# A change to a kernel

A Trainium2 kernel in raw Bass. Each change is traced through the code before it is run; then its result is given, and at the end why.

## The inputs

From the reference program:

~~~python
kernel_name = 'mk_hybrid_d1_jaxref_r8_938b57'
~~~

The reference program's inputs, by name, type and shape:

~~~text
L0_attn_a_x: float32 [32, 256, 128]
L0_attn_b_W: float32 [128, 128]
L0_ffn_norm1_w: float32 [128]
L0_ffn_norm2_w: float32 [128]
L0_ffn_Wq: float32 [128, 128]
L0_ffn_Wdkv: float32 [64, 128]
L0_ffn_Wuk: float32 [128, 64]
L0_ffn_Wuv: float32 [128, 64]
L0_ffn_Wo: float32 [128, 128]
L0_ffn_ln_g: float32 [64]
L0_ffn_ln_b: float32 [64]
L0_ffn_gate_w: float32 [4, 128]
L0_ffn_gate_b: float32 [4]
L0_ffn_W1: float32 [4, 512, 128]
L0_ffn_b1: float32 [4, 512]
L0_ffn_W2: float32 [4, 128, 512]
L0_ffn_b2: float32 [4, 128]
~~~

## The kernel

This version passes the check below. Parts that the changes do not touch are left out, as marked.

~~~python
from contextlib import ExitStack
import concourse.bass as bass
from concourse import mybir
F32 = mybir.dt.float32
BF16 = mybir.dt.bfloat16
ALU = mybir.AluOpType
ACT = mybir.ActivationFunctionType
AX = mybir.AxisListType.X
B, T, D = 32, 256, 128
P = 128
TC = T // P
H, HD = 16, 8
G, V = 4, 4
NP = H // 2
QUAD = 32
TERM = 2 * HD
Q_TERMS, K_TERMS = "hhmmlh", "hmhmhl"
ROWS = len(Q_TERMS) * TERM
ALL_ROWS = ROWS + 2
LAT = 64
E, HID = 4, 512
J = HID // P
BAND = 64
# ... lines 24 to 37 stand in the diff
        "u2 out zr_t | lat | d0 u3 | q u4 | - | lat_t | k d1 | v | u5 | - | - | u6 | - | d2 | - | - | u7 | -",
        "f_t f_out | d3 | - | att_t | - | y | - | f_h | - | xm_t | - | - | n0 | - | logit | - | n1 | -"),
    "dve": (
        "out | lat | - | c0 q | - | split_q | k c1 | - | split_k | - | - | - | - | - | - | f_norm_a c2 | - | "
        "f_norm_b mask",
        "f_out | f_centre | c3 | - | - | y | - | f_split xm | - | - | - | norm_a | - | - | norm_b norm_c | "
        "route_a route_b | - | f_mask"),
    "act": (
        "r2 zr_t lat | - | r3 | - | - | lat_t r4 | - | v | - | r5 | - | r6 | - | - | - | - | - | -",
        "- | r7 | - | att_t | - | - | save_x | f_split save | f_h | xm_t | - | - | - | rn0 | - | - | rn1 | -"),
# ... lines 48 to 50 left out
    "sp": (
# ... lines 52 to 86 left out
        self.first = s if self.first_full else s - B
        self.next = s + 1 if self.next_full else s + (1 - B)
        self.core, self.post, self.experts = s - 1, s - 2, s - 3
# ... lines 90 to 118 left out
class Core:
    def __init__(self, kind, sem, banks):
        self.kind, self.causal = kind, kind == "causal"
        self.banks = banks
        if self.causal:
            self.q_units = [(0, 0, 2, P), (1, 0, 1, T), (1, 1, 1, T)]
# ... lines 125 to 134 stand in the diff
        self.masked = sem(f"{kind}_k_masked")
        self.values = sem(f"{kind}_values_ready")
        self.scores_q = sem(f"{kind}_scores_q")
# ... lines 138 to 140 left out
        self.scores_k = sem(f"{kind}_scores_k")
        self.probs = sem(f"{kind}_probs_ready")
# ... lines 143 to 147 left out
    def key_bank(self, idx):
        return self.banks[idx % len(self.banks)]
class Norm:
    def __init__(self, kind, sem):
        self.chain = sem(f"{kind}_dve_chain")
# ... lines 153 to 159 stand in the diff
            return ctx.enter_context(nc.sbuf_tensor(name, shape, dt))
        def sem(name):
            return ctx.enter_context(nc.semaphore(name))
        w_b = sb("w_b", [P, D])
        w_q, w_qr = sb("w_q", [P, D]), sb("w_qr", [P, D])
        w_dkv = sb("w_dkv", [P, LAT])
        w_uk, w_ukr, w_uv = sb("w_uk", [LAT, D]), sb("w_ukr", [LAT, D]), sb("w_uv", [LAT, D])
        w_o = sb("w_o", [P, D])
        w_gate = sb("w_gate", [P, E])
        w_1 = sb("w_1", [P, E, HID])
        w_2 = sb("w_2", [P, E, J, D])
        b_1 = sb("b_1", [P, E * J])
        b_2 = sb("b_2", [P, E, D])
        b_gate = sb("b_gate", [P, E])
# ... lines 174 to 180 stand in the diff
            return c_sb[:, a:b]
        ident = const("ident")
        x_all = sb("x_all", [P, B * T])
        x_in = sb("x_in", [P, T])
        x_res = sb("x_res", [P, T])
        x_mid = sb("x_mid", [P, T])
        z_f = sb("z_f", [P, TC, D])
        z = sb("z", [P, TC, D])
        xz_c = sb("xz_c", [P, T])
        z_old, xz_old = sb("z_old", [P, T]), sb("xz_old", [P, T])
        zr = sb("zr", [P, TC, D])
# ... lines 192 to 200 left out
        rope_a, rope_b = sb("rope_a", [P, T]), sb("rope_b", [P, T])
        mean = sb("mean", [P, 2])
        spacer = sb("spacer", [P, 1])
# ... lines 204 to 216 stand in the diff
        wt_sb = sb("wt_sb", [P, 2, T])
        rsum = sb("rsum", [P, G, TC, V])
        att_f, att_c = sb("att_f", [P, TC, H, HD]), sb("att_c", [P, TC, H, HD])
        att_t = sb("att_t", [P, T])
        y1 = sb("y1", [P, TC, D])
        sq = sb("sq", [P, TC, D])
        xm = sb("xm", [P, TC, D])
# ... lines 224 to 229 left out
        y_b = sb("y_b", [P, TC, D])
# ... lines 231 to 240 left out
        SQ, SK, WT, TR, SIDE, EX = bank[0:2], bank[2:4], bank[4], bank[5], bank[6], bank[7]
        tr_max = TR[:, 256:512].bitcast(BF16)
        f_banks, c_banks = (*SK, *SQ), tuple(SK)
        consts_loaded, masks_ready = sem("consts_loaded"), sem("causal_masks_ready")
        loaded, consts_ready, zeroed, ones_set = sem("weights_loaded"), sem("consts_ready"), sem("zeroed"), sem("ones_set")
        x_loaded, x_moved = sem("x_loaded"), sem("x_moved")
        full, causal = Core("full", sem, f_banks), Core("causal", sem, c_banks)
        f_n, c_n, b_n = Norm("full", sem), Norm("causal", sem), Norm("band", sem)
# ... lines 249 to 251 left out
        centred = sem("centred")
# ... lines 253 to 284 left out
        def _(sp):
            def stack(core, buf, n, which, sides):
                parts, q_stack, k_raw, _ = buf
                count = n * core.parts + which + 1
                for part, ready in (("h", core.high), ("m", core.mid), ("l", core.low)):
                    sp.wait_ge(ready, count)
                    for terms, dst, done, side in ((Q_TERMS, q_stack, core.stacked_q, "q"), (K_TERMS, k_raw, core.stacked_k, "k")):
                        for t, of in enumerate(terms):
                            if of == part and side in sides:
                                sp.dma_start(dst[t * TERM:(t + 1) * TERM, :, :].rearrange("r g t -> r (g t)"),
                                             parts[part][:, which, :]).then_inc(done, 16)
            def one(r):
                def step(name):
                    if name == "split_q":
                        stack(causal, c_buf, r.core, 0, "q")
# ... lines 300 to 306 stand in the diff
                        sp.wait_ge(res_done, r.s + 1)
                        if r.next_full:
                            load_x(r.next)
                        else:
                            sp.wait_ge(left, 16 * (B - 4) if r.like < B + 3 else 16 * B)
                            sp.dma_start(x_in[:], x_all[:, bass.ds(r.next * T, T)]).then_inc(x_moved, 16)
                    elif name == "keep":
                        sp.wait_ge(combined, r.experts * E + E)
                        if r.like - 3 < B:
                            sp.dma_start(x_all[:, bass.ds(r.experts * T, T)], acc_out[:]).then_inc(left, 16)
                        else:
                            sp.dma_start(out_d[bass.ds(r.experts - B, 1), :, :, :].rearrange("o p c d -> (o p) c d"),
                                         acc_out[:].rearrange("p (c d) -> p c d", c=TC)).then_inc(left, 16)
                for part in r.steps("sp"):
                    for slot in part:
                        for name in slot:
# ... lines 323 to 335 stand in the diff
            rounds(sp, one)
            sp.wait_ge(left, 16 * 2 * B)
        @block.gpsimd
        def _(pool):
            for tensor, value in ((values_f, 0.0), (values_c, 0.0), (lat_n, 0.0), (minus_half, -0.5)):
                nc.gpsimd.memset(tensor[:], value).then_inc(zeroed, 1)
            pool.wait_ge(zeroed, 4)
            for tensor in (values_f, values_c):
                nc.gpsimd.memset(tensor[:, :, :, HD:HD + 1], 1.0).then_inc(ones_set, 1)
            pool.wait_ge(ones_set, 2)
            def inverse_root(dst, src, ready, done, n):
                pool.wait_ge(ready, n + 1)
                nc.gpsimd.tensor_tensor(dst[:], src[:], minus_half[:], ALU.pow).then_inc(done, 1)
            def square(b, first=False):
                pool.wait_ge(centred, b + 1)
                if not first:
                    pool.wait_ge(head_sb, b)
                nc.gpsimd.tensor_tensor(sq_f[:], qk_f[:, 0, :], qk_f[:, 0, :], ALU.mult).then_inc(squared, 1)
# ... lines 354 to 378 left out
        def _(act):
            act.wait_ge(ones_set, 2)
            def activate(k, m, wide):
                e, u = divmod(k, 2)
                ps = up_bank(k, wide)
# ... lines 384 to 386 left out
                for i in range(2):
                    j = 2 * u + i
                    last = nc.scalar.activation(hidden[:, e % 2, j, :], ps[:, i * T:(i + 1) * T], ACT.Relu,
                                                bias=b_1[:, e * J + j:e * J + j + 1])
                last.then_inc(relu, 1)
            def copy_x(r, normed, b):
                act.wait_ge(normed, b + 1)
                if r is not None and r.has_first:
                    act.wait_ge(x_mid_a if r.first_full else x_mid_b, r.first + 1)
                nc.scalar.copy(x_res[:], x_in[:]).then_inc(res_done, 1)
# ... lines 397 to 412 stand in the diff
                def exponentials(g, u):
                    kc, i0, pairs, q0 = core.k_units[u]
                    idx = g * core.nk + u
# ... lines 416 to 421 stand in the diff
                                         ACT.Exp).then_inc(core.probs, 1)
                slot(0)
                for g in range(G):
                    slot(4 * g + 1)
                    if core.causal:
                        act.wait_ge(core.max_t, n * G + g + 1)
                        nc.scalar.copy(q_stack[ROWS:ALL_ROWS, 2 * g:2 * g + 2, :],
                                       tr_max[ROWS:ALL_ROWS, :].rearrange("p (i q) -> p i q", i=2)).then_inc(core.shift, 1)
                        if g:
                            copy_weighted(g - 1)
                        slot(4 * g + 2)
                    exponentials(g, 0)
                    exponentials(g, 1)
                    if not core.causal:
                        if g:
                            copy_weighted(g - 1)
                        slot(4 * g + 2)
                    slot(4 * g + 3)
                    for u in range(2, core.nk):
                        exponentials(g, u)
                    slot(4 * g + 4)
                copy_weighted(G - 1)
                slot(SLOTS - 1)
            def one(r):
                if r.like == 1:
                    act.wait_ge(loaded, ALL_LOADED)
                def step(name):
# ... lines 449 to 453 left out
                    elif name == "save":
# ... lines 455 to 458 left out
                        nc.scalar.copy(xz_old[:], xz_c[:]).then_inc(saved, 1)
# ... lines 460 to 462 left out
                    elif name == "lat":
                        act.wait_ge(lat_ps, r.core + 1)
                        nc.scalar.copy(lat_sb[:], SIDE[:, 0:TC * LAT]).then_inc(lat_copied, 1)
# ... lines 466 to 469 left out
                    elif name == "v":
# ... lines 471 to 474 left out
                        last.then_inc(causal.values, 1)
                    elif name == "att_t":
                        act.wait_ge(att_tps, r.post + 1)
                        nc.scalar.copy(att_t[:], SIDE[:, 0:T]).then_inc(att_tsb, 1)
# ... lines 479 to 489 left out
                    elif name == "b_t":
                        act.wait_ge(b_n.t, r.first + 1)
                        nc.scalar.copy(z_bt[:], SQ[0][:, 0:T]).then_inc(b_n.t_sb, 1)
                    elif name == "b_w":
                        act.wait_ge(t_ps, r.first + 1)
                        nc.scalar.copy(t_t[:], SQ[1][:, 0:T]).then_inc(t_sb, 1)
                    elif name == "b_soft":
                        act.wait_ge(bmax_done, r.first + 1)
                        for c in range(TC):
                            last = nc.scalar.activation(p_band[:, c, :], s_band[:, c, :], ACT.Exp, bias=nmax[:, c:c + 1],
                                                        accum_out=sum_band[:, c:c + 1])
                        last.then_inc(p_done, 1)
                    elif name == "b_pt":
                        act.wait_ge(pt_ps, r.first + 1)
                        nc.scalar.copy(pt_band[:].rearrange("p c q -> p (c q)"), SK[1][:, 0:TC * T]).then_inc(pt_sb, 1)
                first, second = r.steps("act")
                def slots(part):
                    def slot(i):
                        for name in part[i]:
# ... lines 509 to 520 stand in the diff
            copy_x(None, f_n.done, 0)
            copy_values_full(0)
            copy_shift(0, first=True)
# ... lines 524 to 540 stand in the diff
                key = chain.name
                if begin:
                    done[key] = 0
                def link(ins):
# ... lines 545 to 548 left out
                return link
            def ended(chain, per):
                assert done[chain.name] == per, (chain.name, done[chain.name], per)
            def combine(e, m, wide, first):
# ... lines 553 to 555 left out
                nc.vector.tensor_tensor(y_b[:], down_bank(e, wide)[:, 0:T].rearrange("p (c d) -> p c d", c=TC),
                                        b_2[:, e:e + 1, :].to_broadcast([P, TC, D]), ALU.add).then_inc(biased, 1)
# ... lines 558 to 567 left out
            def moments(link, src, width, ready):
                for c in range(TC):
                    last = nc.vector.bn_stats(stats[:, c, :], src[:, c * width:(c + 1) * width])
                link(last)
# ... lines 572 to 574 left out
                link(last)
                nc.vector.tensor_scalar(var_eps[:], mv[:, :, 1], LN_EPS, None, ALU.add).then_inc(ready, 1)
            def normalise(dst, src, width):
                for c in range(TC):
                    last = nc.vector.tensor_scalar(dst[:, c, 0:width], src[:, c * width:(c + 1) * width], mv[:, c, 0:1],
                                                   rstd[:, c:c + 1], ALU.subtract, ALU.mult)
                return last
# ... lines 582 to 595 stand in the diff
                parts, count = buf[0], n * core.parts + which + 1
                high, mid, low = (parts[x][:, which, :] for x in "hml")
                nc.vector.tensor_copy(high, src[:, which, :]).then_inc(core.high, 1)
                dve.wait_ge(core.high, count)
                link(nc.vector.tensor_tensor(rest[:, which, :], src[:, which, :], high, ALU.subtract))
                nc.vector.tensor_copy(mid, rest[:, which, :]).then_inc(core.mid, 1)
                dve.wait_ge(core.mid, count)
                nc.vector.tensor_tensor(low, rest[:, which, :], mid, ALU.subtract).then_inc(core.low, 1)
            def mask(core, buf, n):
                _, _, k_raw, k_stack = buf
                dve.wait_ge(core.stacked_k, n * (16 * len(K_TERMS)) + 16 * len(K_TERMS))
                for a, b in ((0, NP // G), (NP // G, NP)):
                    for v in range(2):
                        last = nc.vector.tensor_scalar(k_stack[0:ROWS, a:b, v, :], k_raw[:, a:b, :],
                                                       const("headmask")[0:ROWS, v:v + 1], None, ALU.mult)
                    last.then_inc(core.masked, 1)
            def divide(core, att, n, g):
                dve.wait_ge(core.out_t, n * G + g + 1)
                o = TR[:, 0:T].rearrange("p (c v r) -> p c v r", c=TC, r=QUAD)
                nc.vector.reciprocal(rsum[:, g, :, :], o[:, :, :, HD]).then_inc(core.recip, 1)
                dve.wait_ge(core.recip, n * G + g + 1)
                nc.vector.tensor_tensor(att[:, :, g * V:(g + 1) * V, :], o[:, :, :, 0:HD],
                                        rsum[:, g, :, :].unsqueeze(3).to_broadcast([P, TC, V, HD]), ALU.mult).then_inc(core.normed, 1)
            def attend(core, att, n, slot):
                def row_max(g, u):
                    c, i0, pairs, keys = core.q_units[u]
                    idx = g * core.nq + u
                    dve.wait_ge(core.scores_q, n * (G * core.nq) + idx + 1)
                    nc.vector.reduce_max(maxima[:, 2 * g + i0:2 * g + i0 + pairs, c, :],
                                         SQ[idx % 2][:, 0:2 * pairs * keys].rearrange("p (i v k) -> p i v k", i=pairs, k=keys),
                                         AX).then_inc(core.maxed, 1)
                if core.causal:
                    row_max(0, 0)
                    row_max(0, 1)
                slot(0)
                if core.causal:
                    row_max(0, 2)
                for g in range(G):
                    more = core.causal and g + 1 < G
                    if more:
                        row_max(g + 1, 0)
                    slot(4 * g + 1)
                    if more:
                        row_max(g + 1, 1)
                    slot(4 * g + 2)
                    slot(4 * g + 3)
                    if more:
                        for u in range(2, core.nq):
                            row_max(g + 1, u)
                    if g:
                        divide(core, att, n, g - 1)
                    slot(4 * g + 4)
                slot(SLOTS - 1)
# ... lines 649 to 655 stand in the diff
                post = chain_of(post_chain, CHAIN_POST, r.post)
                norm = chain_of(norm_chain, CHAIN_NORM, r.s)
                band = chain_of(band_chain, CHAIN_BAND, r.first)
                if r.next_full:
                    nxt = chain_of(f_n.chain, CHAIN_NEXT_FULL, r.next)
                else:
                    nxt = chain_of(b_n.chain, CHAIN_NEXT_BAND, r.next)
                def step(name):
# ... lines 664 to 687 left out
                    elif name == "f_out":
                        divide(full, att_f, r.first, G - 1)
                        dve.wait_ge(full.normed, r.first * G + G)
# ... lines 691 to 695 left out
                    elif name == "y":
# ... lines 697 to 705 left out
                        nc.vector.tensor_scalar(ms[:], sqr[:], 1.0 / D, RMS_EPS, ALU.mult, ALU.add).then_inc(y_ms, 1)
# ... lines 707 to 718 left out
                        post(nc.vector.tensor_tensor(ranked[:], ranked[:], const("priority").unsqueeze(1).to_broadcast([P, TC, E]), ALU.mult))
# ... lines 720 to 726 left out
                    elif name == "norm_b":
# ... lines 728 to 733 left out
                        normalise(z, x_mid, D).then_inc(c_n.done, 1)
# ... lines 735 to 741 left out
                    elif name == "f_norm_a":
                        if r.next_full:
                            dve.wait_ge(x_loaded, 16 * r.next + 16)
                            done[f_n.chain.name] = 0
                            moments(nxt, x_in, D, f_n.var)
                        else:
                            dve.wait_ge(x_moved, 16 * r.next + 16)
                            done[b_n.chain.name] = 0
                            moments(nxt, x_in, D, b_n.var)
                            ended(b_n.chain, CHAIN_NEXT_BAND)
                    elif name == "f_norm_b":
                        if r.next_full:
                            normalise_full(r.next)
                        else:
                            dve.wait_ge(b_n.rstd, r.next + 1)
# ... lines 757 to 767 stand in the diff
                        dve.wait_ge(res_done, r.s + 1)
                        nc.vector.tensor_tensor(xz[:], x_res[:], z_f[:].rearrange("p c d -> p (c d)"), ALU.add)
                    elif name == "b_s":
                        dve.wait_ge(s_ps, r.first + 1)
                        band(nc.vector.tensor_tensor(s_band[:].rearrange("p c k -> p (c k)"), SK[0][:, 0:TC * T], const("band"), ALU.add))
                        band(nc.vector.reduce_max(bmax[:], s_band[:], AX))
                        nc.vector.tensor_scalar(nmax[:], bmax[:], -1.0, None, ALU.mult).then_inc(bmax_done, 1)
                    elif name == "b_ra":
# ... lines 776 to 778 left out
                        for c in range(TC):
                            last = nc.vector.tensor_scalar(ra[:, c, :], SQ[0][:, c * D:(c + 1) * D], r_band[:, c:c + 1], 0.0,
# ... lines 781 to 788 left out
                def rope(which, cos, sin, read, n):
                    nc.vector.tensor_tensor(rope_a[:], SIDE[:, 0:T], const(cos), ALU.mult)
                    nc.vector.tensor_tensor(rope_b[:], SIDE[:, T:2 * T], const(sin), ALU.mult).then_inc(read, 1)
                    dve.wait_ge(read, n + 1)
                    pro(nc.vector.tensor_tensor(qk_c[:, which, :], rope_a[:], rope_b[:], ALU.add))
                first, second = r.steps("dve")
                def slots(part):
                    def slot(i):
                        for name in part[i]:
                            step(name)
                    return slot
                if r.has_first and r.first_full:
                    attend(full, att_f, r.first, slots(first))
                else:
                    for i in range(SLOTS):
                        slots(first)(i)
                if r.has_core:
                    attend(causal, att_c, r.core, slots(second))
                else:
                    for i in range(SLOTS):
                        slots(second)(i)
            nxt0 = chain_of(f_n.chain, CHAIN_NEXT_FULL, 0, begin=True)
# ... lines 811 to 826 stand in the diff
                if k == 0:
                    pe.wait_ge(xm_tsb, m + 1)
                if not wide or k == 2:
# ... lines 830 to 835 left out
                elif k == 3:
                    if core_before:
                        pe.wait_ge(causal.normed, (m + 2) * G)
# ... lines 839 to 844 left out
            def down_product(e, m, wide, core_before):
                ps = down_bank(e, wide)
# ... lines 847 to 849 left out
                elif wide and e == 0 and core_before:
                    pe.wait_ge(causal.weighted_sb, (m + 2) * G)
                for c in range(TC):
                    for j in range(J):
                        last = mm(ps[:, c * D:(c + 1) * D], hidden[:, e % 2, j, c * P:(c + 1) * P], w_2[:, e, j, :],
                                  start=j == 0, stop=j == J - 1)
                last.then_inc(down, 1)
            def transpose2(dst, src, done):
                for c in range(TC):
                    last = nc.tensor.transpose(dst[:, c * P:(c + 1) * P], src(c), ident)
                last.then_inc(done, 1)
            def transpose_out(core, n, g):
                pe.wait_ge(core.weighted_sb, n * G + g + 1)
                if core.causal:
                    pe.wait_ge(core.shift, n * G + min(g + 2, G))
                if g:
# ... lines 866 to 872 stand in the diff
                    ps = SQ[idx % 2]
# ... lines 874 to 886 stand in the diff
                    if g == 0 and tr_free:
                        pe.wait_ge(*tr_free)
                    if g >= 2:
                        pe.wait_ge(core.normed, n * G + g - 1)
                    for i in range(2):
                        for c in range(TC):
                            last = nc.tensor.transpose(tr_max[ROWS:ALL_ROWS, i * T + c * P:i * T + (c + 1) * P],
                                                       maxima[:, 2 * g + i, c, :], ident_b[:])
                    last.then_inc(core.max_t, 1)
                def key_side(g, u):
                    kc, i0, pairs, q0 = core.k_units[u]
                    idx = g * core.nk + u
                    ps = core.key_bank(idx)
                    deep = len(core.banks)
                    if u == 0 and core.causal:
                        pe.wait_ge(core.shift, n * G + g + 1)
                    if idx >= deep:
# ... lines 904 to 916 stand in the diff
                        pe.wait_ge(core.weighted_sb, n * G + g)
                    elif wt_free:
                        pe.wait_ge(*wt_free)
                    for kc in range(TC):
                        q0 = P if core.causal and kc else 0
                        for v in range(V):
                            last = mm(WT[v * QUAD:(v + 1) * QUAD, q0:T], values[:, kc, g * V + v, :],
# ... lines 924 to 946 stand in the diff
                            if tr_free:
                                pe.wait_ge(*tr_free)
                        weigh(g)
                        if g:
# ... lines 951 to 956 stand in the diff
                for u in range(2, core.nq):
                    query_side(0, u)
                pe.wait_ge(core.masked, 2 * n + 2)
                for g in range(G):
# ... lines 961 to 963 left out
                    slot(4 * g + 1)
# ... lines 965 to 988 left out
            def head_norms(b):
                pe.wait_ge(squared, b + 1)
                mm(SIDE[0:H, 0:T], const("headsum"), sq_f[:]).then_inc(head_ps, 1)
            def one(r):
# ... lines 993 to 996 left out
                def step(name):
# ... lines 998 to 1014 left out
                    elif name == "q":
                        pe.wait_ge(lat_copied, n + 1)
                        mm(SIDE[:, 0:T], w_q[:], z_t[:])
                        mm(SIDE[:, T:2 * T], w_qr[:], z_t[:]).then_inc(q_ps, 1)
# ... lines 1019 to 1022 left out
                    elif name == "k":
                        pe.wait_ge(lat_tsb, n + 1)
                        mm(SIDE[:, 0:T], w_uk[:], lat_t[:])
                        mm(SIDE[:, T:2 * T], w_ukr[:], lat_t[:]).then_inc(k_ps, 1)
# ... lines 1027 to 1035 left out
                    elif name == "att_t":
                        pe.wait_ge(causal.normed, r.post * G + G)
                        if r.has_next and r.next_full:
                            pe.wait_ge(centred, r.next + 1)
                        elif r.has_core:
                            pe.wait_ge(causal.values, n + 1)
# ... lines 1042 to 1047 left out
                    elif name == "xm_t":
                        pe.wait_ge(xm_done, r.post + 1)
                        if r.next_full:
                            pe.wait_ge(head_sb, r.next + 1)
# ... lines 1052 to 1061 left out
                    elif name == "f_t":
                        if r.has_core:
                            pe.wait_ge(causal.values, n + 1)
# ... lines 1065 to 1068 left out
                    elif name == "b_w":
                        pe.wait_ge(b_n.t_sb, r.first + 1)
                        mm(SQ[1][:, 0:T], w_b[:], z_bt[:]).then_inc(t_ps, 1)
# ... lines 1072 to 1083 left out
                    elif name == "b_ra":
                        pe.wait_ge(pt_sb, r.first + 1)
                        for c in range(TC):
                            for kc in range(TC):
                                last = mm(SQ[0][:, c * D:(c + 1) * D], pt_band[:, kc, c * P:(c + 1) * P], z_f[:, kc, :],
                                          start=kc == 0, stop=kc == TC - 1)
                        last.then_inc(ra_ps, 1)
                first, second = r.steps("pe")
                def slots(part):
                    def slot(i):
                        for name in part[i]:
                            step(name)
# ... lines 1096 to 1102 stand in the diff
                if r.has_core:
                    if r.has_first and r.first_full:
                        tr_free = (full.normed, (r.first + 1) * G)
                    else:
                        tr_free = None
                        if r.wide and r.has_experts:
                            tr_free = (relu, (r.experts + 1) * (2 * E))
                        elif r.like >= 2:
                            tr_free = (causal.normed, (r.s - 1) * G)
                    wt_free = (biased, (r.experts + 1) * E - 1) if r.wide and r.has_experts else None
                    attend(causal, c_buf, values_c, n, tr_free, wt_free, slots(second))
                else:
                    for i in range(SLOTS):
                        slots(second)(i)
# ... lines 1117 to 1119 left out
def constants():
    import numpy as np
    c = np.zeros((P, CST_COLS), np.float32)
    def put(name, a):
        c[:, CST[name][0]:CST[name][1]] = a
# ... lines 1125 to 1135 stand in the diff
    half = HD // 2
    inv = (1.0 / np.float32(10000.0) ** (np.arange(half, dtype=np.float32) / np.float32(half))).astype(np.float32)
    ang = np.arange(T, dtype=np.float32)[:, None] * inv[None, :]
    dim = (r // NP) % HD
    cos, sin = np.cos(ang).T[dim % half], np.sin(ang).T[dim % half] * np.where(dim < half, -1, 1)[:, None]
    scale = 1.0 / np.sqrt(HD)
    put("cos_q", cos * scale)
# ... lines 1143 to 1151 stand in the diff
    import numpy as np
    import concourse.bacc as bacc
    from concourse.bass_utils import run_bass_kernel_spmd
    a = {k.replace("L0_", ""): np.asarray(v) for k, v in inputs.items()}
    order = np.arange(D).reshape(NP, TERM).T.reshape(-1)
    partner = (order // HD) * HD + (order % HD + HD // 2) % HD
    pad = np.zeros(D - LAT, np.float32)
# ... lines 1159 to 1181 left out
~~~

## The check

Each version is built for the chip and then run in the instruction-level simulator with its race detector on. The run must end, and the outputs must be finite and agree with the reference within bounds. A version can fail by a data race, a semaphore race, a deadlock, NaN or inf, wrong values, a read of memory that it has not written, or a refusal by the build. The simulator fills memory that was never written with NaN and refuses most reads of bytes that still belong to an earlier tile.

## Change 1, to the kernel above

~~~diff
--- before.py
+++ after.py
@@ -24,14 +24,16 @@
 LN_EPS, RMS_EPS = 1e-5, 1e-6
 BIG = 1e30
 BOUND = 52.0
+HALF = P // 2
+KEYED = HD + 1
 CST, CST_COLS = {}, 0
-for _name, _n in (("ident", P), ("headmask", 2), ("shiftsel", 2), ("headsum", H), ("priority", E),
-                  ("qmask0", V * P), ("qmask1", 2 * T), ("kmask0", 2 * T), ("kmask1", V * P),
+for _name, _n in (("ident", P), ("minus", P), ("headmask", 2), ("shiftsel", 2), ("headsum", H), ("priority", E),
+                  ("qmask", V * P), ("kmask", V * P),
                   ("band", TC * T), ("cos_q", T), ("sin_q", T), ("cos_k", T), ("sin_k", T)):
     CST[_name] = (CST_COLS, CST_COLS + _n)
     CST_COLS += _n
 FIRST_CONSTS = CST["priority"][1]
-QM0, QM1, KM0, KM1 = range(4)
+QMASK, KMASK = range(2)
 SLOTS = 4 * G + 2
 ROUND_A = {
     "pe": (
@@ -125,10 +127,10 @@
             self.k_units = [(0, 0, 1, 0), (0, 1, 1, 0), (1, 0, 2, P)]
         else:
             self.q_units = []
-            self.k_units = [(c, i, 1, 0) for c in range(TC) for i in (0, 1)]
+            self.k_units = [(0, i, 1, 0) for i in range(V)]
         self.nq, self.nk = len(self.q_units), len(self.k_units)
         self.parts = 1 if kind == "full" else 2
-        self.q_copies = len(Q_TERMS) + (0 if self.causal else 1)
+        self.q_copies = len(Q_TERMS) if self.causal else 2 * 3
         self.high, self.mid, self.low = (sem(f"{kind}_{n}_part") for n in ("high", "mid", "low"))
         self.stacked_q = sem(f"{kind}_q_stacked")
         self.stacked_k = sem(f"{kind}_k_stacked")
@@ -153,7 +155,7 @@
         self.var, self.rstd = sem(f"{kind}_var"), sem(f"{kind}_rstd")
         self.done = sem(f"{kind}_normalised")
         self.t, self.t_sb = sem(f"{kind}_norm_t"), sem(f"{kind}_norm_t_sb")
-CHAIN_NEXT_FULL, CHAIN_NEXT_BAND, CHAIN_BAND, CHAIN_NORM, CHAIN_PRO, CHAIN_POST = 5, 2, 4, 4, 6, 7
+CHAIN_NEXT_FULL, CHAIN_NEXT_BAND, CHAIN_BAND, CHAIN_NORM, CHAIN_PRO, CHAIN_POST = 4, 2, 4, 4, 6, 7
 def build(nc, x, wb, wq, wqr, wdkv, wuk, wukr, wuv, wo, gate, w1, w2, b1, b2, gate_b, cols, cst, out):
     with ExitStack() as ctx:
         def sb(name, shape, dt=F32):
@@ -174,7 +176,7 @@
         col = sb("col", [P, 4])
         c_sb = sb("c_sb", [P, CST_COLS])
         ident_b = sb("ident_b", [P, P], BF16)
-        masks_b = sb("masks_b", [P, 4, 512], BF16)
+        masks_b = sb("masks_b", [P, 2, V * P], BF16)
         minus_half = sb("minus_half", [P, TC])
         def const(name):
             a, b = CST[name]
@@ -204,13 +206,14 @@
         qk_f = sb("qk_f", [P, 1, T])
         qk_c = sb("qk_c", [P, 2, T])
         sq_f = sb("sq_f", [P, T])
-        shift_f = sb("shift_f", [H, T], BF16)
+        shift_f = sb("shift_f", [H, T])
         rest = sb("rest", [P, 2, T])
         def stack_buffers(kind, n):
             parts = {x: sb(f"part_{x}_{kind}", [P, n, T], BF16) for x in "hml"}
             return (parts, sb(f"q_stack_{kind}", [P, NP, T], BF16), sb(f"k_raw_{kind}", [ROWS, NP, T], BF16),
                     sb(f"k_stack_{kind}", [P, NP, 2, T], BF16))
-        f_buf, c_buf = stack_buffers("full", 1), stack_buffers("causal", 2)
+        c_buf = stack_buffers("causal", 2)
+        f_keys, f_queries = sb("f_keys", [P, NP, T]), sb("f_queries", [P, NP, T])
         maxima = sb("maxima", [P, NP, TC, 2], BF16)
         probs = sb("probs", [P, 2, TC, V, T])
         values_f, values_c = sb("values_f", [P, TC, H, QUAD]), sb("values_c", [P, TC, H, QUAD])
@@ -300,7 +303,7 @@
                     elif name == "split_k":
                         stack(causal, c_buf, r.core, 1, "k")
                     elif name == "f_split":
-                        stack(full, f_buf, r.next, 0, "qk")
+                        spread_heads(r.next)
                     elif name == "f_h":
                         shift_rows(r.next)
                     elif name == "x_load":
@@ -323,13 +326,25 @@
                             step(name)
             def shift_rows(b):
                 sp.wait_ge(head_sb, b + 1)
-                sp.dma_start(f_buf[1][ROWS:ALL_ROWS, :, :].rearrange("r g t -> r (g t)"), shift_f[:]).then_inc(full.stacked_q, 16)
+                for i in range(2):
+                    row = i * HALF + HD
+                    sp.dma_start(f_queries[row:row + 1, :, :].rearrange("r j t -> r (j t)"),
+                                 shift_f[i * NP:(i + 1) * NP, :]).then_inc(full.stacked_q, 16)
+            def spread_heads(b):
+                sp.wait_ge(centred, b + 1)
+                for dst in (f_keys, f_queries):
+                    for i in range(2):
+                        sp.dma_start(dst[i * HALF:i * HALF + HD, :, :].rearrange("e j t -> e (j t)"),
+                                     qk_f[i * HALF:(i + 1) * HALF, 0, :]).then_inc(full.stacked_q, 16)
             def load_x(b):
                 sp.dma_start(x_in[:].rearrange("p (c d) -> p c d", c=TC),
                              x_d[bass.ds(b, 1), :, :, :].rearrange("o p c d -> (o p) c d")).then_inc(x_loaded, 16)
             load_x(0)
             sp.dma_start(c_sb[:, 0:FIRST_CONSTS], cst[:, 0:FIRST_CONSTS]).then_inc(consts_loaded, 16)
-            stack(full, f_buf, 0, 0, "qk")
+            for i in range(2):
+                sp.dma_start(f_keys[i * HALF + HD:i * HALF + KEYED, :, :].rearrange("r j t -> r (j t)"),
+                             cst[0:NP * T // P, CST["minus"][0]:CST["minus"][1]]).then_inc(consts_loaded, 16)
+            spread_heads(0)
             shift_rows(0)
             for dst, src in LOADS:
                 sp.dma_start(dst, src).then_inc(loaded, 16)
@@ -397,16 +412,16 @@
             def copy_values_full(b):
                 act.wait_ge(f_n.done, b + 1)
                 for c in range(TC):
-                    last = nc.scalar.copy(values_f[:, c, :, 0:HD].rearrange("p (g f) e -> p g f e", g=NP),
-                                          z_f[:, c, :].rearrange("p (f e g) -> p g f e", f=2, e=HD))
+                    last = nc.scalar.copy(values_f[:, c, :, 0:HD].rearrange("p (j i) e -> p j i e", i=2),
+                                          z_f[:, c, :].rearrange("p (i e j) -> p j i e", i=2, e=HD))
                 last.then_inc(full.values, 1)
             def copy_shift(b, first=False):
                 act.wait_ge(head_ps, b + 1)
                 if not first:
                     act.wait_ge(full.stacked_q, 16 * full.q_copies * b)
                 nc.scalar.activation(shift_f[:], SIDE[0:H, 0:T], ACT.Copy, bias=BOUND).then_inc(head_sb, 1)
-            def attend(core, buf, n, slot):
-                q_stack = buf[1]
+            def attend(core, n, slot):
+                q_stack = c_buf[1]
                 def copy_weighted(g):
                     act.wait_ge(core.weighted, n * G + g + 1)
                     nc.scalar.copy(wt_sb[:, g % 2, :], WT[:, 0:T]).then_inc(core.weighted_sb, 1)
@@ -416,6 +431,10 @@
                     act.wait_ge(core.scores_k, n * (G * core.nk) + idx + 1)
                     if u == 0 and g >= 2:
                         act.wait_ge(core.weighted, n * G + g - 1)
+                    if not core.causal:
+                        nc.scalar.activation(probs[:, g % 2, :, i0, :], core.key_bank(idx)[:].rearrange("p (c q) -> p c q", c=TC),
+                                             ACT.Exp).then_inc(core.probs, 1)
+                        return
                     w = T - q0
                     nc.scalar.activation(probs[:, g % 2, kc, 2 * i0:2 * (i0 + pairs), q0:T],
                                          core.key_bank(idx)[:, 0:2 * pairs * w].rearrange("p (v q) -> p v q", q=w),
@@ -509,12 +528,12 @@
                             step(name)
                     return slot
                 if r.has_first and r.first_full:
-                    attend(full, f_buf, r.first, slots(first))
+                    attend(full, r.first, slots(first))
                 else:
                     for i in range(SLOTS):
                         slots(first)(i)
                 if r.has_core:
-                    attend(causal, c_buf, r.core, slots(second))
+                    attend(causal, r.core, slots(second))
                 else:
                     for i in range(SLOTS):
                         slots(second)(i)
@@ -524,17 +543,15 @@
             rounds(act, one)
         @block.vector
         def _(dve):
-            dve.wait_ge(consts_loaded, 16)
+            dve.wait_ge(consts_loaded, 16 * 3)
             dve.wait_ge(ones_set, 2)
             nc.vector.tensor_copy(ident_b[:], ident)
-            for _, _, _, k_stack in (f_buf, c_buf):
-                last = nc.vector.memset(k_stack[ROWS:ALL_ROWS, :, :, :], 1.0)
-            last.then_inc(consts_ready, 1)
+            k_stack = c_buf[3]
+            nc.vector.memset(k_stack[ROWS:ALL_ROWS, :, :, :], 1.0).then_inc(consts_ready, 1)
             dve.wait_ge(consts_ready, 1)
-            for _, _, _, k_stack in (f_buf, c_buf):
-                for v in range(2):
-                    last = nc.vector.tensor_scalar(k_stack[ROWS:ALL_ROWS, :, v, :], k_stack[ROWS:ALL_ROWS, :, v, :],
-                                                   const("shiftsel")[ROWS:ALL_ROWS, v:v + 1], None, ALU.mult)
+            for v in range(2):
+                last = nc.vector.tensor_scalar(k_stack[ROWS:ALL_ROWS, :, v, :], k_stack[ROWS:ALL_ROWS, :, v, :],
+                                               const("shiftsel")[ROWS:ALL_ROWS, v:v + 1], None, ALU.mult)
             last.then_inc(consts_ready, 1)
             done = {}
             def chain_of(chain, per, n, begin=False):
@@ -582,14 +599,16 @@
             def normalise_full(b):
                 dve.wait_ge(f_n.rstd, b + 1)
                 for c in range(TC):
-                    last = nc.vector.tensor_scalar(z_f[:, c, :].rearrange("p (r g) -> p g r", g=NP),
-                                                   x_in[:, c * D:(c + 1) * D].rearrange("p (g r) -> p g r", g=NP),
+                    last = nc.vector.tensor_scalar(z_f[:, c, :].rearrange("p (i e j) -> p j i e", i=2, e=HD),
+                                                   x_in[:, c * D:(c + 1) * D].rearrange("p (j i e) -> p j i e", i=2, e=HD),
                                                    mv[:, c, 0:1], rstd[:, c:c + 1], ALU.subtract, ALU.mult)
                 last.then_inc(f_n.done, 1)
-            def centre(link, b):
+            def centre(link, b, first=False):
                 dve.wait_ge(f_n.t, b + 1)
                 link(nc.vector.reduce_sum(mean[:, 0:1], SIDE[:, 0:T], AX))
                 link(nc.vector.tensor_scalar(mean[:, 1:2], mean[:, 0:1], 1.0 / T, None, ALU.mult))
+                if not first:
+                    dve.wait_ge(full.stacked_q, 16 * full.q_copies * b)
                 nc.vector.tensor_scalar(qk_f[:, 0, :], SIDE[:, 0:T], mean[:, 1:2], None, ALU.subtract).then_inc(centred, 1)
                 dve.wait_ge(centred, b + 1)
             def split(core, buf, link, n, which, src):
@@ -649,7 +668,7 @@
             def one(r):
                 if r.like == 1:
                     dve.wait_ge(loaded, ALL_LOADED)
-                    for i, name in enumerate(("qmask0", "qmask1", "kmask0", "kmask1")):
+                    for i, name in enumerate(("qmask", "kmask")):
                         last = nc.vector.tensor_copy(masks_b[:, i, :], const(name))
                     last.then_inc(masks_ready, 1)
                 pro = chain_of(c_n.chain, CHAIN_PRO, r.core)
@@ -757,11 +776,7 @@
                             normalise(z_f, x_in, D).then_inc(b_n.done, 1)
                     elif name == "f_centre":
                         centre(nxt, r.next)
-                    elif name == "f_split":
-                        split(full, f_buf, nxt, r.next, 0, qk_f)
                         ended(f_n.chain, CHAIN_NEXT_FULL)
-                    elif name == "f_mask":
-                        mask(full, f_buf, r.next)
                     elif name == "b_t":
                         done[band_chain.name] = 0
                         dve.wait_ge(b_n.done, r.first + 1)
@@ -811,16 +826,16 @@
             dve.wait_ge(x_loaded, 16)
             moments(nxt0, x_in, D, f_n.var)
             normalise_full(0)
-            centre(nxt0, 0)
-            split(full, f_buf, nxt0, 0, 0, qk_f)
-            mask(full, f_buf, 0)
+            centre(nxt0, 0, first=True)
             rounds(dve, one)
         @block.tensor
         def _(pe):
-            pe.wait_ge(consts_loaded, 16)
+            pe.wait_ge(consts_loaded, 16 * 3)
             pe.wait_ge(consts_ready, 2)
             def mm(o, lhs_t, rhs, start=True, stop=True):
                 return nc.tensor.matmul(o, lhs_t, rhs, start=start, stop=stop)
+            def mm_onto(o, lhs_t, rhs, stop):
+                return nc.tensor.matmul(o, lhs_t, rhs, start=False, stop=stop, skip_group_check=True)
             def up_product(k, m, wide, first=False, core_before=True):
                 e, u = divmod(k, 2)
                 ps = up_bank(k, wide)
@@ -866,7 +881,8 @@
                     pe.wait_ge(core.normed, n * G + g)
                 transpose2(TR, lambda c: wt_sb[:, g % 2, c * P:(c + 1) * P], core.out_t)
             def attend(core, buf, values, n, tr_free, wt_free, slot):
-                _, q_stack, _, k_stack = buf
+                if core.causal:
+                    _, q_stack, _, k_stack = buf
                 def query_side(g, u):
                     c, i0, pairs, keys = core.q_units[u]
                     idx = g * core.nq + u
@@ -874,13 +890,17 @@
                     if idx >= 2:
                         pe.wait_ge(core.maxed, n * (G * core.nq) + idx - 1)
                     if core.causal:
-                        mm(ps[:], ident_b[:], masks_b[:, QM0 if c == 0 else QM1, :], stop=False)
+                        heads = 2 * pairs
+                        mm(ps[:, 0:heads * keys].rearrange("p (v k) -> p v k", k=keys)[:, :, c * P:(c + 1) * P], ident_b[:],
+                           masks_b[:, QMASK, 0:heads * P].rearrange("p (v k) -> p v k", k=P))
                     w = 2 * keys
                     for i in range(pairs):
                         pair = 2 * g + i0 + i
-                        last = mm(ps[:, i * w:(i + 1) * w].rearrange("p (v k) -> p v k", k=keys),
-                                  q_stack[0:ROWS, pair, c * P:(c + 1) * P], k_stack[0:ROWS, pair, :, 0:keys],
-                                  start=not core.causal, stop=not core.causal or i == pairs - 1)
+                        last = mm_onto(ps[:, i * w:(i + 1) * w].rearrange("p (v k) -> p v k", k=keys),
+                                       q_stack[0:ROWS, pair, c * P:(c + 1) * P], k_stack[0:ROWS, pair, :, 0:keys],
+                                       stop=i == pairs - 1) if core.causal else mm(
+                                           ps[:, i * w:(i + 1) * w].rearrange("p (v k) -> p v k", k=keys),
+                                           q_stack[0:ROWS, pair, c * P:(c + 1) * P], k_stack[0:ROWS, pair, :, 0:keys])
                     last.then_inc(core.scores_q, 1)
                 def transpose_max(g):
                     pe.wait_ge(core.maxed, n * (G * core.nq) + (g + 1) * core.nq)
@@ -904,13 +924,27 @@
                         pe.wait_ge(core.probs, n * (G * core.nk) + idx - deep + 1)
                     w = T - q0
                     if core.causal:
-                        mm(ps[:], ident_b[:], masks_b[:, KM0 if kc == 0 else KM1, :], stop=False)
+                        heads = 2 * pairs
+                        mm(ps[:, 0:heads * w].rearrange("p (v q) -> p v q", q=w)[:, :, 0:P], ident_b[:],
+                           masks_b[:, KMASK, 0:heads * P].rearrange("p (v q) -> p v q", q=P))
                     for i in range(2 * pairs):
                         pair, v = 2 * g + i0 + i // 2, i % 2
-                        last = mm(ps[:, i * w:(i + 1) * w], k_stack[0:ALL_ROWS, pair, v, kc * P:(kc + 1) * P],
-                                  q_stack[0:ALL_ROWS, pair, q0:T], start=not core.causal,
-                                  stop=not core.causal or i == 2 * pairs - 1)
+                        last = mm_onto(ps[:, i * w:(i + 1) * w], k_stack[0:ALL_ROWS, pair, v, kc * P:(kc + 1) * P],
+                                       q_stack[0:ALL_ROWS, pair, q0:T], stop=i == 2 * pairs - 1) if core.causal else mm(
+                                           ps[:, i * w:(i + 1) * w], k_stack[0:ALL_ROWS, pair, v, kc * P:(kc + 1) * P],
+                                           q_stack[0:ALL_ROWS, pair, q0:T])
                     last.then_inc(core.scores_k, 1)
+                def key_pair(g, j):
+                    idx = g * core.nk + 2 * j
+                    deep = len(core.banks)
+                    if idx >= deep:
+                        pe.wait_ge(core.probs, n * (G * core.nk) + idx - deep + 2)
+                    for kc in range(TC):
+                        for i in range(2):
+                            rows = slice(i * HALF, i * HALF + KEYED)
+                            last = mm(core.key_bank(idx + i)[:, kc * T:(kc + 1) * T],
+                                      f_keys[rows, 2 * g + j, kc * P:(kc + 1) * P], f_queries[rows, 2 * g + j, :])
+                    last.then_inc(core.scores_k, 2)
                 def weigh(g):
                     pe.wait_ge(core.probs, n * (G * core.nk) + (g + 1) * core.nk)
                     if g:
@@ -924,23 +958,19 @@
                                       probs[:, g % 2, kc, v, q0:T], start=kc == 0, stop=kc == TC - 1)
                     last.then_inc(core.weighted, 1)
                 pe.wait_ge(core.stacked_q, n * (16 * core.q_copies) + 16 * core.q_copies)
-                pe.wait_ge(core.masked, 2 * n + 1)
                 if not core.causal:
-                    pe.wait_ge(core.masked, 2 * n + 2)
-                    for u in range(core.nk):
-                        key_side(0, u)
+                    key_pair(0, 0)
+                    key_pair(0, 1)
                     slot(0)
                     for g in range(G):
                         more = g + 1 < G
                         slot(4 * g + 1)
                         if more:
-                            key_side(g + 1, 0)
-                            key_side(g + 1, 1)
+                            key_pair(g + 1, 0)
                         slot(4 * g + 2)
                         slot(4 * g + 3)
                         if more:
-                            key_side(g + 1, 2)
-                            key_side(g + 1, 3)
+                            key_pair(g + 1, 1)
                         slot(4 * g + 4)
                         if g == 0:
                             pe.wait_ge(core.values, n + 1)
@@ -951,6 +981,7 @@
                             transpose_out(core, n, g - 1)
                     slot(SLOTS - 1)
                     return
+                pe.wait_ge(core.masked, 2 * n + 1)
                 query_side(0, 0)
                 query_side(0, 1)
                 slot(0)
@@ -1096,7 +1127,7 @@
                     return slot
                 if r.has_first and r.first_full:
                     tr_free = (causal.normed, (r.s - 1) * G) if r.like >= 2 else None
-                    attend(full, f_buf, values_f, r.first, tr_free, None, slots(first))
+                    attend(full, None, values_f, r.first, tr_free, None, slots(first))
                 else:
                     for i in range(SLOTS):
                         slots(first)(i)
@@ -1125,11 +1156,8 @@
     r = np.arange(P)
     put("ident", np.eye(P, dtype=np.float32))
     later_key = np.where(r[None, :] > r[:, None], np.float32(-BIG), np.float32(0))
-    zero = np.zeros((P, P), np.float32)
-    put("qmask0", np.tile(later_key, (1, V)))
-    put("qmask1", np.tile(np.concatenate([zero, later_key], 1), (1, 2)))
-    put("kmask0", np.tile(np.concatenate([later_key.T, zero], 1), (1, 2)))
-    put("kmask1", np.tile(later_key.T, (1, V)))
+    put("qmask", np.tile(later_key, (1, V)))
+    put("kmask", np.tile(later_key.T, (1, V)))
     k = np.arange(T)
     put("band", np.concatenate([np.where(np.abs(c0 * P + r[:, None] - k[None, :]) > BAND, np.float32(-BIG), np.float32(0))
                                 for c0 in range(TC)], 1))
@@ -1143,9 +1171,10 @@
     put("sin_q", sin * scale)
     put("cos_k", cos)
     put("sin_k", sin)
+    put("minus", np.full((P, P), -1, np.float32))
     put("headmask", (r % TERM)[:, None] // HD == np.arange(2)[None, :])
     put("shiftsel", -((r - ROWS)[:, None] == np.arange(2)[None, :]).astype(np.float32))
-    put("headsum", (r // NP // HD * NP + r % NP)[:, None] == np.arange(H)[None, :])
+    put("headsum", (r // HALF * NP + r % NP)[:, None] == np.arange(H)[None, :])
     put("priority", np.arange(E, 0, -1)[None, :])
     return c
 def kernel(**inputs):
~~~

### Trace

1. Hunks in order.
 - Constants: `HALF=64`, `KEYED=9`. `minus` (128 columns) is added, and four 512-column masks become `qmask`, `kmask`.
 - `Core("full")`: `k_units` are `(0,i,1,0)`, nk=4, `q_copies`=6. `CHAIN_NEXT_FULL` goes from 5 to 4.
 - Buffers: `masks_b` [P,2,512]; `shift_f` fp32; `f_buf` replaced by fp32 `f_keys`, `f_queries` [P,8,256].
 - SP: `spread_heads`, two-part `shift_rows`, two `minus` DMAs on `consts_loaded`.
 - ACT: `copy_values_full` pattern, full exponentials over a whole bank.
 - DVE: start waits, k_stack setup for causal only, `normalise_full` pattern, a `stacked_q` wait in `centre`, full split and mask removed.
 - PE: `key_pair`, narrower causal mask product with `mm_onto`, `masked` waits only for causal.
 - Host: masks, `minus`, `headsum`.

2. Space. Removed: parts 3*512=1536, q_stack 4096, k_raw 4096, k_stack 8192, in all 17920 bytes. Added: 2*8192=16384. `masks_b` loses 2048, `shift_f` gains 512, `c_sb` loses 896*4=3584. SBUF use falls.

3. Layout. The old z_f view `(r g)` with r=16 puts element (j,i,e) at (8i+e)*8+j. The new `(i e j)` gives 64i+8e+j, the same number. Input order `(g r)` equals `(j i e)`. So z_f is laid out as before, and `values_f` head 2j+i reads the right columns. `headsum` had r//8//8*8 + r%8; now r//64*8 + r%8, which is equal.

4. Does the spread land correctly? The destination walks e, j, t over rows 64i+e. The source rows 64i..64i+63 walk 8e+j. Both hold 8*2048 = 64*256 elements and match in order. Shift: `shift_f[8i:8i+8]` holds sums for h=8i+j and goes to row 64i+8 as (j,t). The minus source is 16*128=2048 values into one row of 2048. The product over nine rows is k·q - shift, which is what the stack with `shiftsel` computed. Rows 9-63 and 73-127 are never read, so their NaN stays out.

5. Constant waits. `consts_loaded` gets 16 from `c_sb` and 16 from each minus DMA, total 48. PE and DVE both wait for 48, the full total, so a partial mixture of completions cannot satisfy it. SP issues all three before blocking in `spread_heads(0)`, so the start cannot lock: DVE centres batch 0 from PE's transpose, and then SP proceeds.

6. `stacked_q`. Per batch there are 4 spreads and 2 shifts, 96 counts. PE waits 96n+96. `centre(b)` waits 96b before it overwrites `qk_f`; `spread_heads(b)` follows `centred` b+1. Hence batch b's increments begin only after 96b is complete, and `copy_shift`'s 96b wait is not filled by later DMAs either. The Skill's page on DMA says completion is not ordered between DMAs; each wait here is for a whole total. Pool's read of `qk_f` is ordered too, through squared, head_ps, head_sb and the shift DMA.

7. Can the spread for batch n+1 overwrite `f_keys` while PE still reads batch n? DVE runs `f_out` in slot 0 of the second half, with `divide(full, att_f, r.first, G - 1)` waiting for the last `out_t`. PE issues that transpose after every `key_pair`, and matmuls complete in order. `f_centre` is in slot 1 and SP waits for its increment. That closes the overwrite, for the shift row as well.

8. Chain count. `moments` links twice and `centre` twice: 4. The removed split held the fifth. `ended` sits after `centre`, matching 4. The DVE table still names `f_split` and `f_mask` with no printed branch; whether a closing `else` exists is in the omitted lines.

9. `key_pair` by hand. (0,0): idx 0,1 into SK[0], SK[1]; (0,1): idx 2,3 into SQ[0], SQ[1]; no probs wait. (1,0): idx=4, waits 16n+2, the reads of idx 0 and 1. (1,1): idx=6, waits 16n+4. (3,1): idx=14, waits 16n+12. ACT waits 16n+idx+1 and PE adds 2 per pair after all four products. Exponentials (g,0),(g,1) need 4g+2, supplied by `key_pair(g,0)`; no cycle. Each bank holds kc*256+q, 512 fp32, exactly 2 KiB, and ACT writes `probs[:, g%2, :, v, :]` as `weigh` reads it.

10. Row tiles. Operands start at partitions 0 and 64, both allowed starts. Products of adjacent row tiles go to different banks (`idx + i`), so the concurrent writes meet no shared bank. Two start=True products share a bank in disjoint columns; the second clears only written-bits and nothing accumulates there later.

11. Is `then_inc(core.scores_k, 2)` legal? The Trainium skill's overview lists compute increments as 1. Whether the builder refuses 2 on a matmul is not shown. DMA increments already use values above 1 through the same call; this stays a modest risk.

12. Causal mask. Unit (0,0,2,128): mask over all 512 columns. Unit (1,0,1,256): view [2,256], slice 128:256, 256 mask columns. Key unit kc=0: w=256, slice 0:128 with `later_key.T`; kc=1: w=128, four heads. The mask product starts the bank, clearing its bits and setting only the masked columns. `mm_onto` with start=False then adds on those and overwrites the others. This is the behaviour the Trainium skill's PSUM page gives for bits clear or set, so stale unmasked columns are not added. All partitions are covered.

13. Removed `masked` waits on PE: does bank reuse at the next round rest on them? SQ: the last `transpose_max` waits all `maxed`. SK: causal `weigh(3)` waits all `probs`. WT: `transpose_out` waits `weighted_sb`. TR has `tr_free`. Those close the attention banks. `f_mask` also came after `route_a`, so PE's slot 0 (`zr_t`) may now run earlier relative to DVE's routing read; the `zr_t` and `logit` waits are omitted, so nothing is concluded from them.

14. Probs reuse by ACT at g=0,1 follows its own `copy_weighted(3)`, which waited for the last `weighted`; g>=2 waits `weighted`. `masks_b` is filled by two ordered copies, and `masks_ready` follows the last.

15. Weighing: no fault appears in the printed lines. The riskiest new access is the DMA overwrite of `f_keys`, closed by `divide(full, att_f, r.first, G - 1)` ahead of `f_centre`. Remaining doubt lies in the increment of 2 and in the ordering once supplied by the removed `masked` wait. The forecast is a pass.

Verdict before the run: it passes the check (chance of passing: 76 in 100).

### Result

The version passed the check. It also gave the right result on a Trainium2 chip.

## Why change 1 passed

A near version deadlocked:

~~~text
DeadlockException: Deadlock detected!
simulate(): machine quiescent with 20 timeline(s) still parked — deadlock:
  core 0 I-2142: parked on SemWait { wait: SyncWait { sync_type: semaphore, id: 100, ant_name: Some("consts_loaded"), wait_mode: sem_ge_imm, wait_value: Some(48), wait_reg: None }, receive_overhead_ns: 11 }
  core 0 I-449: parked on SemWait { wait: SyncWait { sync_type: semaphore, id: 145, ant_name: Some("full_var"), wait_mode: sem_ge_imm, wait_value: Some(1), wait_reg: None }, receive_overhead_ns: 35 }
[cut]
~~~

From that version to this one:

~~~diff
--- before.py
+++ after.py
@@ -342,8 +342,8 @@
             load_x(0)
             sp.dma_start(c_sb[:, 0:FIRST_CONSTS], cst[:, 0:FIRST_CONSTS]).then_inc(consts_loaded, 16)
-            spread_heads(0)
             for i in range(2):
                 sp.dma_start(f_keys[i * HALF + HD:i * HALF + KEYED, :, :].rearrange("r j t -> r (j t)"),
                              cst[0:NP * T // P, CST["minus"][0]:CST["minus"][1]]).then_inc(consts_loaded, 16)
+            spread_heads(0)
             shift_rows(0)
             for dst, src in LOADS:
~~~

The easiest place to break is the start. PE and DVE both open with `consts_loaded, 16 * 3`, and the three increments of 16 come from the first constants load and two `minus` DMAs on SP. `spread_heads(0)` begins with `sp.wait_ge(centred, b + 1)`. `centred` is incremented only by DVE, after it has passed 48 and after PE has supplied the transpose. The code decides the case: every DMA counted in the 48 must be issued before SP first waits on anything that lies behind that 48. Here the `for i in range(2)` loop stands ahead of `spread_heads(0)`, so all three can complete.

In the near version `spread_heads(0)` comes first. SP then waits for `centred` with only 16 of 48 issued. DVE and PE cannot pass 48, so `centred` never rises, and the two `minus` DMAs are never issued. The message shows one waiter parked on `consts_loaded` at 48; its engine is not named, likely PE or DVE. The waiter on `full_var` at 1 is likely Pool's inverse root, since DVE's `moments` produces that count. SP's own parked line is not in the printed part. The cycle follows from program order alone, so the near version would likely hang a chip as well; not run.

The trace in hindsight. The forecast was right. Step 5 decided it: "SP issues all three before blocking in `spread_heads(0)`", and 3 × 16 = 48 recounts. Step 6 recounts as 4 + 2 DMAs, 96 per batch; step 9's waits of 16n+2, 16n+4 and 16n+12 hold. Step 11's doubt is settled: the build accepted `then_inc(core.scores_k, 2)` and the chip gave the right result. Steps 8 and 13 left points to omitted lines: a closing `else` in the DVE steps, and the waits of `zr_t` and `logit`. The check passed with both as they stand, and the chip result was right. The ordering in step 13 is still not shown from printed lines.

To carry over. When a start-up wait total is raised to cover added DMAs, check that the issuing queue sends every counted DMA before its first wait on a result produced behind that same total.
